# Parallel block: layer norm, 16-head attention, top-1 expert feed-forward, residual sum

A Trainium2 kernel in raw Bass, and a series of changes to it. Each change is traced through the code, then its result is given.

The kernel normalises 4096 rows, forms queries and keys as three bf16 parts stored in DRAM, and runs attention as 128 units of one head and 512 queries each. For each unit the tensor engine fills the PSUM `ring` for the row maxima, which the vector engine reduces, and fills `st` for the scores, which the scalar engine exponentiates into `probs`; the products with `v_unit` accumulate in `pv`. Pool splits the negated maxima into three parts, prepares values, scatters token numbers into expert slots and gathers rows for 23 expert blocks. The sync engine moves keys, queries, expert weights and results. Engines are ordered only by counting semaphores; on the sync and Pool engines many of the waits go through the helper `wait_alone`.

## The inputs

The reference program's inputs, by name, type and shape:

~~~text
L0_attn_x: float32 [1, 4096, 256]
L0_attn_Wqkv: float32 [256, 768]
L0_attn_bqkv: float32 [768]
L0_attn_Wout: float32 [256, 256]
L0_attn_bout: float32 [256]
L0_ffn_wr: float32 [256, 8]
L0_ffn_br: float32 [8]
L0_ffn_w1: float32 [8, 256, 1024]
L0_ffn_b1: float32 [8, 1024]
L0_ffn_w2: float32 [8, 1024, 256]
L0_ffn_b2: float32 [8, 256]
~~~

## The kernel

This version passes the check below. Parts that the changes do not touch are left out, as marked.

~~~python
import concourse.bass as bass
from concourse import mybir
from contextlib import ExitStack
F32 = mybir.dt.float32
BF16 = mybir.dt.bfloat16
I32 = mybir.dt.int32
ACT = mybir.ActivationFunctionType
ALU = mybir.AluOpType
X_AXIS = mybir.AxisListType.X
P = 128
S = 4096
E = 256
H = 16
D = E // H
KH = E // P
TILES = S // P
EPS = 1e-5
PARTS = 3
SPLIT_ROWS = 6 * D
SHIFT_ROWS = SPLIT_ROWS + PARTS
QB = 512
NQB = S // QB
UNITS = H * NQB
QT = QB // P
KT = S // P
KCHUNK = 1024
NKC = S // KCHUNK
CHUNKS = QT * NKC
ITEMS = CHUNKS + 1
BATCH = 8
NBATCH = KT // BATCH
PBUFS = 16
STBUFS = 3
VCOL = 32
KBUFS = 3
DMA = 16
QUERY_GROUPS = ((0, 3, 0), (3, 2, 1), (5, 1, 2))
KEY_GROUPS = ((0, 3, 0), (3, 2, 0), (5, 1, 0))
N_EXPERTS = 8
F = 1024
FT = F // P
RB = 256
RT = RB // P
BLOCKS = S // RB + N_EXPERTS - 1
SLOTS = BLOCKS * RB
COUNT_STEPS = S // RB
def wait(engine, sem, value):
    if not isinstance(value, int) or value > 0:
        engine.wait_ge(sem, value)
def wait_alone(engine, sem, value, turns):
    wait(engine, sem, value)
    engine.sem_inc(turns, 1)
def ring_base(step):
    return 0 if isinstance(step, int) and step == -2 else 33 + ITEMS * step
def build(nc, x, w_qk, w_vr, b_qk, b_vr, w_out, b_out, w1, b1, w2, b2,
          c_ident, c_identb, c_sel, c_before, c_ones, c_route, c_tokens, out):
    ctx = ExitStack()
    with ctx:
        def sb(name, shape, dtype=F32):
            return ctx.enter_context(nc.sbuf_tensor(name, shape, dtype))
        def sem(name):
            return ctx.enter_context(nc.semaphore(name))
        q_parts = nc.dram_tensor("q_parts", (H, PARTS, D, S), BF16).ap()
        k_parts = nc.dram_tensor("k_parts", (H, PARTS, D, S), BF16).ap()
        xn_rows = nc.dram_tensor("xn_rows", (S, E), F32).ap()
        slot_tokens = nc.dram_tensor("slot_tokens", (SLOTS, 1), I32).ap()
        y_rows = nc.dram_tensor("y_rows", (SLOTS, E), F32).ap()
# ... lines 68 to 143 left out
        ring = ctx.enter_context(nc.psum_tensor("ring", [P, 2, 2, 512], F32))
        st = ctx.enter_context(nc.psum_tensor("st", [P, STBUFS, 512], F32))
        pv = ctx.enter_context(nc.psum_tensor("pv", [P, 512], F32))
        def bank(n):
            return ring[:, n // 2, n % 2, :]
# ... lines 149 to 159 left out
        qk_f32_ready = sem("qk_f32_ready")
        qk_copied = sem("qk_copied")
        rest_ready = sem("rest_ready")
        part2_ready = sem("part2_ready")
        part3_ready = sem("part3_ready")
        stored = [sem(f"stored{n}") for n in range(2)]
        sp_turns = sem("sp_turns")
        pool_turns = sem("pool_turns")
        k_first = sem("k_first")
        k_loaded = sem("k_loaded")
        qm_loaded = [sem(f"qm_loaded{n}") for n in range(2)]
        qe_loaded = [sem(f"qe_loaded{n}") for n in range(2)]
        ones_ready = sem("ones_ready")
        ring_full = sem("ring_full")
        ring_free = sem("ring_free")
        st_ready = sem("st_ready")
# ... lines 176 to 201 left out
        gathered = [sem(f"gathered{n}") for n in range(2)]
        xgT_ready = sem("xgT_ready")
        xgT_copied = sem("xgT_copied")
        h_ready = sem("h_ready")
        gelu_done = sem("gelu_done")
        y_ready = sem("y_ready")
        y_copied = sem("y_copied")
        y_stored = [sem(f"y_stored{n}") for n in range(2)]
        y_back_ready = [sem(f"y_back_ready{c}") for c in range(4)]
        summed = sem("summed")
        xv = x.rearrange("(t p) e -> p t e", p=P)
        outv = out.rearrange("(t p) e -> p t e", p=P)
        CH = TILES // 4
        W_LOADS = 14
        W_BLOCK = 4 * DMA
        QK_LOADS = 3 * DMA
        QE_LOADS = 2 * QK_LOADS
        block = ctx.enter_context(nc.Block())
        @block.sync
        def _(sp):
            for c in range(4):
                sp.dma_start(x_sb[:, c * CH:(c + 1) * CH, :], xv[:, c * CH:(c + 1) * CH, :]).then_inc(x_loaded[c], 16)
            sp.dma_start(ident[:, :], c_ident).then_inc(w_loaded, 16)
            sp.dma_start(identb[:, :], c_identb).then_inc(w_loaded, 16)
            sp.dma_start(wvr_sb[:, :, :], w_vr.rearrange("(k p) n -> p k n", p=P)).then_inc(w_loaded, 16)
            sp.dma_start(bvr_sb[:, :], b_vr.partition_broadcast(P)).then_inc(w_loaded, 16)
            sp.dma_start(wqk_sb[:, :, :], w_qk.rearrange("(k p) n -> p k n", p=P)).then_inc(w_loaded, 16)
            sp.dma_start(bqk_sb[:, :], b_qk).then_inc(w_loaded, 16)
            sp.dma_start(sel[:, :], c_sel).then_inc(w_loaded, 16)
            sp.dma_start(wout_sb[:, :, :], w_out.rearrange("(k p) n -> p k n", p=P)).then_inc(w_loaded, 16)
            sp.dma_start(bout_sb[:, :], b_out.partition_broadcast(P)).then_inc(w_loaded, 16)
            sp.dma_start(before[:, :], c_before).then_inc(w_loaded, 16)
            sp.dma_start(ones[:, :], c_ones).then_inc(w_loaded, 16)
            sp.dma_start(route_c[:, :], c_route.partition_broadcast(P)).then_inc(w_loaded, 16)
            sp.dma_start(tokens[:, :], c_tokens).then_inc(w_loaded, 16)
            sp.dma_start(b1_all[:, :], b1).then_inc(w_loaded, 16)
            for c in range(4):
                sp.wait_ge(xn_ready, (c + 1) * CH)
                sp.dma_start(xn_rows.rearrange("(t p) e -> p t e", p=P)[:, c * CH:(c + 1) * CH, :],
                             xn[:, c * CH:(c + 1) * CH, :]).then_inc(xn_stored, 16)
            sp.wait_ge(zeroed, 1)
            sp.dma_start(slot_tokens.rearrange("(p c) o -> p (c o)", p=P), no_tokens[:, :]).then_inc(slots_zeroed, 16)
            def store_parts(nc_, mt):
                dst = (q_parts, q_parts, k_parts, k_parts)[mt]
                h0 = 8 * (mt % 2)
                wait_alone(sp, part3_ready, 4 * nc_ + mt + 1, sp_turns)
                for part in range(PARTS):
                    sp.dma_start(dst[h0:h0 + 8, part, :, bass.ds(nc_ * 512, 512)],
                                 qk_stage[:, mt % 2, part, :]).then_inc(stored[mt % 2], 16)
            with sp.Fori(0, S // 512) as nc_:
                for mt in range(4):
                    store_parts(nc_, mt)
            for n in range(2):
                wait(sp, stored[n], 16 * PARTS * 16)
            def load_keys(head, at, signal):
                for g, n, part in KEY_GROUPS:
                    sp.dma_start(keys[g * D:(g + n) * D, at:at + S],
                                 k_parts[head, part:part + n, :, :].rearrange("a d s -> (a d) s")).then_inc(signal, 16)
            def load_queries(unit, to, signal):
                src = q_parts[bass.ds((unit >> 3) & 15, 1), :, :, bass.ds((unit & 7) * QB, QB)]
                for g, n, part in QUERY_GROUPS:
                    one = src[:, part:part + 1, :, :].rearrange("h a d s -> (h a) d s")
                    sp.dma_start(to[g * D:(g + n) * D, :], one.to_broadcast([n, D, QB])).then_inc(signal, 16)
            load_keys(0, 0, k_first)
            load_queries(0, q_max[:, 0, :], qm_loaded[0])
            load_queries(1, q_max[:, 1, :], qm_loaded[1])
            load_keys(1, S, k_loaded)
            def step(i, t, keys_too=True, exp=True, ahead=True):
                s = 2 * i + t
                if keys_too:
                    wait_alone(sp, k_loaded, QK_LOADS + QK_LOADS * s, sp_turns)
                    wait_alone(sp, st_ready, KT * s, sp_turns)
                    eighth = (s & 7) * 512
                    slot = ((s >> 3) + 2) % KBUFS
                    for g, n, part in KEY_GROUPS:
                        sp.dma_start(keys[g * D:(g + n) * D, bass.ds(slot * S + eighth, 512)],
                                     k_parts[bass.ds(((s >> 3) + 2) & 15, 1), part:part + n, :, bass.ds(eighth, 512)]
                                     .rearrange("h a d s -> (h a d) s")).then_inc(k_loaded, 16)
                if exp:
                    wait_alone(sp, st_ready, KT * s, sp_turns)
                    load_queries(s + 1, q_exp[:, 1 - t, :], qe_loaded[1 - t])
                if ahead:
                    wait_alone(sp, ring_full, ring_base(s), sp_turns)
                    load_queries((s + 3) & 127, q_max[:, 1 - t, :], qm_loaded[1 - t])
                if exp:
                    at = CHUNKS // 2 if ahead or (isinstance(s, int) and s == -1) else 0
                    wait(sp, ring_free, ring_base(s) + at + 1)
                    for part in range(PARTS):
                        sp.dma_start(q_exp[SPLIT_ROWS + part:SPLIT_ROWS + part + 1, 1 - t, :]
                                     .rearrange("a (q c) -> a q c", q=QT),
                                     max_rows[part * QT:(part + 1) * QT, 1 - t, :]).then_inc(qe_loaded[1 - t], 16)
            wait(sp, ring_full, 16)
            load_queries(2, q_max[:, 0, :], qm_loaded[0])
            step(-1, 1, keys_too=False, ahead=False)
            step(0, 0)
            step(0, 1)
            with sp.Fori(1, TILES + 2) as i:
                step(i, 0)
                step(i, 1)
            sp.wait_ge(scattered, TILES * 16)
            sp.dma_start(slot_tok[:, :], slot_tokens.rearrange("(c p) o -> p (c o)", p=P),
                         allow_slow_non_contiguous=True).then_inc(slot_tok_loaded, 16)
            with sp.Fori(TILES + 2, 63) as i:
                step(i, 0)
                step(i, 1)
            step(63, 0, keys_too=False, ahead=False)
            wait(sp, k_loaded, QK_LOADS + QK_LOADS * 126)
            wait(sp, qm_loaded[0], QK_LOADS * 65)
            def load_expert(b, t):
                e = sp.value_load(block_expert[0:1, bass.ds(b, 1)], min_val=0, max_val=N_EXPERTS - 1)
                sp.dma_start(w1_sb[:, t, :, :], w1[bass.ds(e, 1), :, :, :].rearrange("x p k f -> (x p) k f")).then_inc(w_ready[t], 16)
                sp.dma_start(w2_sb[:, t, :, :], w2[bass.ds(e, 1), :, :, :].rearrange("x p f e -> (x p) f e")).then_inc(w_ready[t], 16)
                sp.dma_start(b1_sb[:, t, :], b1_all[:, bass.ds(e * FT, FT)]).then_inc(w_ready[t], 16)
                sp.dma_start(b2_sb[:, t, :], b2[bass.ds(e, 1), :].rearrange("x e -> (x e)").partition_broadcast(P)).then_inc(w_ready[t], 16)
            def expert_step(b, t, load=True):
                wait_alone(sp, y_copied, b + 1, sp_turns)
                sp.dma_start(y_rows[bass.ds(b * RB, RB), :].rearrange("(r p) e -> p r e", p=P), y_sb[:, t, :, :]).then_inc(y_stored[t], 16)
                if load:
                    load_expert(b + 2, t)
            sp.wait_ge(v_unit_ready, UNITS)
            load_expert(0, 0)
            load_expert(1, 1)
            with sp.Fori(0, (BLOCKS - 3) // 2) as i:
                expert_step(2 * i, 0)
                expert_step(2 * i + 1, 1)
            expert_step(BLOCKS - 3, 0)
            expert_step(BLOCKS - 2, 1, load=False)
            expert_step(BLOCKS - 1, 0, load=False)
            for c in range(4):
                wait(sp, summed, (c + 1) * CH)
                sp.dma_start(outv[:, c * CH:(c + 1) * CH, :], x_sb[:, c * CH:(c + 1) * CH, :]).then_inc(out_stored, 16)
            sp.wait_ge(out_stored, 64)
        @block.tensor
        def _(pe):
            pe.wait_ge(w_loaded, W_LOADS * 16)
            def value_tile(kt):
                wait(pe, tr_copied, kt // 2 + 1)
                wait(pe, v_copied, kt - 2)
                for k in range(KH):
                    last = nc.tensor.matmul(st[:, kt % STBUFS, 0:E + N_EXPERTS], xnT[:, k, kt * P:(kt + 1) * P],
                                            wvr_sb[:, k, :], start=(k == 0), stop=(k == KH - 1))
                last.then_inc(v_ready, 1)
# ... lines 344 to 356 left out
            def qk_item(c, mt):
                wait(pe, qk_copied, 4 * c + mt - 3)
                for k in range(KH):
                    last = nc.tensor.matmul(bank(mt), wqk_sb[:, k, mt * P:(mt + 1) * P],
                                            xnT[:, k, bass.ds(c * 512, 512)], start=(k == 0), stop=(k == KH - 1))
                last.then_inc(qk_ready, 1)
            for mt in range(4):
                qk_item(0, mt)
            with pe.Fori(1, S // 512) as c:
                for mt in range(4):
                    qk_item(c, mt)
            pe.wait_ge(qk_copied, 32)
            pe.wait_ge(v_copied, 32)
            pe.wait_ge(ones_ready, 3)
            pe.wait_ge(one_hot_ready, 1)
            oh = one_hot[:, :, :].rearrange("p t e -> p (t e)")
            nc.tensor.matmul(pv[:, 0:KT * N_EXPERTS], before[:, :], oh, start=True, stop=True)
            nc.tensor.matmul(pv[:, KT * N_EXPERTS:], ones[:, :], oh, start=True, stop=True).then_inc(ranks_ready, 1)
            def max_chunk(s, t, c, n, par, key0):
                wait(pe, ring_free, n - 1)
                qt, kc = c // NKC, c % NKC
                for half in range(2):
                    last = nc.tensor.matmul(ring[:, par, half, :], q_max[0:SPLIT_ROWS, t, qt * P:(qt + 1) * P],
                                            keys[0:SPLIT_ROWS, bass.ds(key0 + kc * KCHUNK + half * 512, 512)],
                                            start=True, stop=True)
                last.then_inc(ring_full, 1)
            def aux(s, n, par, maxima, sums):
                wait(pe, ring_free, n - 1)
                if sums:
                    wait(pe, pv_copied, s)
                    for qt in range(QT):
                        last = nc.tensor.matmul(ring[:, par, 0, qt * VCOL:qt * VCOL + D + 1],
                                                pv_sb[:, qt * P:(qt + 1) * P], sel[:, :], start=True, stop=True)
                if maxima:
                    wait(pe, parts_ready, s + 2)
                    last = nc.tensor.transpose(ring[:, par, 1, :].bitcast(BF16)[0:PARTS * QT, 0:P],
                                               max_parts[:, :], identb[:, :])
                last.then_inc(ring_full, 1)
            def pv_batch(s, t, b):
                wait(pe, exp_done, KT * s + BATCH * (b + 1))
                if b == 0:
                    wait(pe, ranks_copied, 1)
                    wait(pe, pv_copied, s)
                    wait(pe, v_unit_ready, s + 1)
                for j in range(BATCH * b, BATCH * (b + 1)):
                    c = 32 * (j % 4)
                    last = nc.tensor.matmul(pv[c:c + VCOL, :], v_unit[:, t, j, :], probs[:, j % PBUFS, :],
                                            start=(j < 4), stop=(j >= KT - 4))
                last.then_inc(pv_done, 1)
            def step(i, t, maxima=True, exp=True, prev=True, aux_max=True, aux_sum=True, base=None):
                s = 2 * i + t
                base = ring_base(s) if base is None else base
                has_aux = aux_max or aux_sum
                if maxima:
                    wait(pe, qm_loaded[t], QK_LOADS * (i + 2))
                    wait(pe, k_first, QK_LOADS)
                    wait(pe, k_loaded, QK_LOADS if isinstance(s, int) and s < 2 else QK_LOADS * s)
                    max_keys = (((s + 2) >> 3) % KBUFS) * S
                if exp:
                    exp_keys = ((s >> 3) % KBUFS) * S
                    wait(pe, qe_loaded[t], QE_LOADS * (i + 1))
                k = 0
                first = (base % 2) if isinstance(base, int) else (1 + t) % 2
                for j in range(KT):
                    if exp:
                        if j == 0:
                            wait(pe, exp_done, KT * s - 1)
                        elif j == 1:
                            wait(pe, exp_done, KT * s)
                        elif j > 2:
                            wait(pe, exp_done, KT * s + j - 2)
                        nc.tensor.matmul(st[:, j % STBUFS, :], keys[0:SHIFT_ROWS, bass.ds(exp_keys + j * P, P)],
                                         q_exp[0:SHIFT_ROWS, t, :], start=True, stop=True).then_inc(st_ready, 1)
                    if j == 16 and has_aux:
                        aux(s, base + k, (first + k) % 2, aux_max, aux_sum)
                        k += 1
                    if maxima and j % 2 == 1:
                        max_chunk(s, t, j // 2, base + k, (first + k) % 2, max_keys)
                        k += 1
                    if j == 4 and prev:
                        pv_batch(s - 1, 1 - t, NBATCH - 1)
                    if j in (12, 20, 28) and exp:
                        pv_batch(s, t, (j - 12) // BATCH)
# ... lines 440 to 446 left out
            END = ring_base(126)
# ... lines 448 to 451 left out
            def project(n):
                wait(pe, ot_copied, n + 1)
                wait(pe, proj_added, n - 1)
                for k in range(KH):
                    last = nc.tensor.matmul(bank(2 + n % 2)[:, 0:E], oT[:, n % 2, k, :], wout_sb[:, k, :],
                                            start=(k == 0), stop=(k == KH - 1))
                last.then_inc(proj_ready, 1)
# ... lines 459 to 468 left out
            def turn_block(b, t, i):
                wait(pe, gathered[t], RT * DMA * (i + 1))
                wait(pe, xgT_copied, b)
                for k in range(KH):
                    for r in range(RT):
                        last = nc.tensor.transpose(st[:, 0, (k * RT + r) * P:(k * RT + r + 1) * P],
                                                   xg[:, t, r, k * P:(k + 1) * P], ident[:, :])
                last.then_inc(xgT_ready, 1)
            def hidden(b, t, i):
                wait(pe, xgT_copied, b + 1)
                wait(pe, w_ready[t], W_BLOCK * (i + 1))
                for f in range(FT):
                    if f % 2 == 0:
                        wait(pe, gelu_done, (FT // 2) * (b - 1) + f // 2 + 1)
                    for k in range(KH):
                        last = nc.tensor.matmul(bank(f // 2)[:, (f % 2) * RB:(f % 2 + 1) * RB], w1_sb[:, t, k, f * P:(f + 1) * P],
                                                xgT[:, t, k, :], start=(k == 0), stop=(k == KH - 1))
                    if f % 2:
                        last.then_inc(h_ready, 1)
            def output(b, t):
                wait(pe, gelu_done, (FT // 2) * (b + 1))
                wait(pe, y_copied, b - 1)
                for r in range(RT):
                    for f in range(FT):
                        last = nc.tensor.matmul(st[:, 1 + t, r * E:(r + 1) * E], hT[:, t, f, r * P:(r + 1) * P],
                                                w2_sb[:, t, f, :], start=(f == 0), stop=(f == FT - 1))
                last.then_inc(y_ready, 1)
            def expert_step(i, t, ahead=True):
                b = 2 * i + t
                hidden(b, t, i)
                if ahead:
                    turn_block(b + 1, 1 - t, i + t)
                output(b, t)
            pe.wait_ge(proj_added, TILES)
            turn_block(0, 0, 0)
            expert_step(0, 0)
# ... lines 505 to 510 left out
        def _(act):
            for c in range(4):
                act.wait_ge(var_ready, c + 1)
                nc.scalar.activation(std[:, c * CH:(c + 1) * CH], var_eps[:, c * CH:(c + 1) * CH], ACT.Sqrt).then_inc(std_ready, 1)
            for n in range(TILES // 2):
                act.wait_ge(tr_ready, n + 1)
                nc.scalar.activation(xnT[:, :, n * 2 * P:(n + 1) * 2 * P],
                                     bank(n % 4).rearrange("p (k s) -> p k s", k=KH), ACT.Copy).then_inc(tr_copied, 1)
            def qk_item(c, mt):
                n = 4 * c + mt
                wait(act, qk_ready, n + 1)
                wait(act, rest_ready, n - 1)
                nc.scalar.activation(qk_f32[:, mt % 2, :], bank(mt), ACT.Identity, bias=bqk_sb[:, mt:mt + 1]).then_inc(qk_f32_ready, 1)
                wait(act, stored[mt % 2], 16 * PARTS * (2 * c + mt // 2))
                nc.scalar.activation(qk_stage[:, mt % 2, 0, :], bank(mt), ACT.Identity, bias=bqk_sb[:, mt:mt + 1]).then_inc(qk_copied, 1)
            act.wait_ge(w_loaded, W_LOADS * 16)
            for mt in range(4):
                qk_item(0, mt)
# ... lines 529 to 531 left out
            def copy_pv(s):
                wait(act, pv_done, NBATCH * s)
                if not (isinstance(s, int) and s < 2):
                    wait(act, ring_full, ring_base(s) - 8 if not (isinstance(s, int) and s > 126) else ring_base(126) + s - 126)
                nc.scalar.activation(pv_sb[:, :], pv[:, :], ACT.Copy).then_inc(pv_copied, 1)
            def step(i, t, prev=True):
                s = 2 * i + t
                for j in range(KT):
                    wait(act, st_ready, KT * s + j + 1)
                    wait(act, pv_done, NBATCH * s + j // BATCH - 1)
                    nc.scalar.activation(probs[:, j % PBUFS, :], st[:, j % STBUFS, :], ACT.Exp, scale=0.25).then_inc(exp_done, 1)
                    if j == 7 and prev:
                        copy_pv(s)
# ... lines 545 to 552 left out
            for n in range(TILES):
                act.wait_ge(ot_ready, n + 1)
                wait(act, proj_ready, n - 1)
                nc.scalar.activation(oT[:, n % 2, :, :].rearrange("p k s -> p (k s)"), bank(n % 2)[:, 0:KH * P], ACT.Copy).then_inc(ot_copied, 1)
            def expert_step(i, t):
                b = 2 * i + t
                wait(act, w_ready[t], W_BLOCK * (i + 1))
                wait(act, y_ready, b - 1)
                for f in range(FT):
                    if f % 2 == 0:
                        wait(act, h_ready, (FT // 2) * b + f // 2 + 1)
                    ins = nc.scalar.activation(hT[:, t, f, :], bank(f // 2)[:, (f % 2) * RB:(f % 2 + 1) * RB],
                                               ACT.Gelu, bias=b1_sb[:, t, f:f + 1])
                    if f % 2:
                        ins.then_inc(gelu_done, 1)
# ... lines 568 to 574 left out
        def _(dve):
            count = [0]
            def chained(ins):
                count[0] += 1
                ins.then_inc(vec, 1)
                dve.wait_ge(vec, count[0])
            def normalise(c):
                lo, hi = c * CH, (c + 1) * CH
                dve.wait_ge(std_ready, c + 1)
                chained(nc.vector.reciprocal(rstd[:, lo:hi], std[:, lo:hi]))
                chained(nc.vector.tensor_tensor(newton[:, lo:hi], rstd[:, lo:hi], rstd[:, lo:hi], ALU.mult))
                chained(nc.vector.tensor_tensor(newton2[:, lo:hi], newton[:, lo:hi], var_eps[:, lo:hi], ALU.mult))
                chained(nc.vector.tensor_scalar(newton[:, lo:hi], newton2[:, lo:hi], -0.5, 1.5, ALU.mult, ALU.add))
                chained(nc.vector.tensor_tensor(std[:, lo:hi], rstd[:, lo:hi], newton[:, lo:hi], ALU.mult))
                for n in range(lo, hi):
                    nc.vector.tensor_scalar(xn[:, n, :], x_sb[:, n, :], mean_var[:, n, 0:1], std[:, n:n + 1],
                                            ALU.subtract, ALU.mult).then_inc(xn_ready, 1)
            for c in range(4):
                lo, hi = c * CH, (c + 1) * CH
                dve.wait_ge(x_loaded[c], 16)
                for n in range(lo, hi):
                    ins = nc.vector.bn_stats(stats[:, n, :], x_sb[:, n, :])
# ... lines 597 to 607 left out
            normalise(3)
            dve.wait_ge(w_loaded, W_LOADS * 16)
            for kt in range(TILES):
                dve.wait_ge(v_ready, kt + 1)
# ... lines 612 to 615 left out
            def over_experts(a):
                return a.unsqueeze(2).to_broadcast([P, a.shape[1], N_EXPERTS])
            def over_rows(a, n):
                return a.unsqueeze(1).to_broadcast([P, n, N_EXPERTS])
# ... lines 620 to 623 left out
            chained(nc.vector.tensor_reduce(top[:, :], scan[:, 1, :, :], axis=X_AXIS, op=ALU.max))
            nc.vector.tensor_tensor(one_hot[:, :, :], over_rows(first_wins, KT), over_experts(top[:, :]), ALU.is_equal).then_inc(one_hot_ready, 1)
            def qk_item(c, mt):
                n = 4 * c + mt
                wait(dve, qk_f32_ready, n + 1)
                wait(dve, qk_copied, n + 1)
                wait(dve, part3_ready, n - 1)
                nc.vector.tensor_tensor(qk_rest[:, mt % 2, :], qk_f32[:, mt % 2, :], qk_stage[:, mt % 2, 0, :], ALU.subtract).then_inc(rest_ready, 1)
                wait(dve, rest_ready, n + 1)
                nc.vector.tensor_copy(qk_stage[:, mt % 2, 1, :], qk_rest[:, mt % 2, :]).then_inc(part2_ready, 1)
# ... lines 634 to 638 left out
            def max_chunk(c, n, par):
                wait(dve, ring_full, n + 1)
                nc.vector.tensor_reduce(chunk_max[:, c // NKC, c % NKC:c % NKC + 1], ring[:, par, :, :].rearrange("p a b -> p (a b)"),
                                        axis=X_AXIS, op=ALU.max).then_inc(ring_free, 1)
            def aux(s, t, n, par, maxima, sums):
                wait(dve, ring_full, n + 1)
                if maxima:
                    w = 1 - t
# ... lines 647 to 658 left out
                last.then_inc(ring_free, 1)
            def step(i, t, aux_max=True, aux_sum=True):
                s = 2 * i + t
                base = ring_base(s)
                first = (base % 2) if isinstance(base, int) else (1 + t) % 2
                k = 0
                wait(dve, neg_ready, s + 2)
                for c in range(CHUNKS):
                    if c == CHUNKS // 2 and (aux_max or aux_sum):
                        aux(s, t, base + k, (first + k) % 2, aux_max, aux_sum)
                        k += 1
                    max_chunk(c, base + k, (first + k) % 2)
                    k += 1
                wait(dve, ring_free, base + k)
                nc.vector.tensor_reduce(neg_max[:, t, :], chunk_max[:, :, :], axis=X_AXIS, op=ALU.max, negate=True).then_inc(neg_ready, 1)
            def route():
                rank, total = ranks[:, 0, :, :], ranks[:, 1, :, :]
# ... lines 676 to 700 left out
                chained(nc.vector.tensor_reduce(top[:, :], other, axis=X_AXIS, op=ALU.add))
                nc.vector.tensor_copy(slots[:, :], top[:, :]).then_inc(slots_ready, 1)
            dve.wait_ge(ranks_ready, 1)
            nc.vector.tensor_copy(ranks[:, :, :, :].rearrange("p a t e -> p (a t e)"), pv[:, :]).then_inc(ranks_copied, 1)
            step(-1, 0, aux_max=False, aux_sum=False)
            step(-1, 1, aux_sum=False)
            step(0, 0, aux_sum=False)
            step(0, 1)
            dve.wait_ge(ranks_copied, 1)
            route()
            with dve.Fori(1, 63) as i:
                step(i, 0)
                step(i, 1)
            END = ring_base(126)
# ... lines 715 to 718 left out
            for n in range(TILES):
                dve.wait_ge(proj_ready, n + 1)
                nc.vector.tensor_tensor(x_sb[:, n, :], bank(2 + n % 2)[:, 0:E], x_sb[:, n, :], ALU.add).then_inc(proj_added, 1)
            def turned(b, t):
                wait(dve, xgT_ready, b + 1)
                wait(dve, h_ready, (FT // 2) * (b - 1))
                nc.vector.tensor_copy(xgT[:, t, :, :].rearrange("p k r -> p (k r)"), st[:, 0, :]).then_inc(xgT_copied, 1)
            def expert_step(i, t, ahead=True):
                b = 2 * i + t
                if ahead:
                    turned(b + 1, 1 - t)
                wait(dve, y_stored[t], DMA * i)
                wait(dve, w_ready[t], W_BLOCK * (i + 1))
                wait(dve, y_ready, b + 1)
                nc.vector.tensor_tensor(y_sb[:, t, :, :], st[:, 1 + t, :].rearrange("p (r e) -> p r e", r=RT),
                                        b2_sb[:, t, :].unsqueeze(1).to_broadcast([P, RT, E]), ALU.add).then_inc(y_copied, 1)
            turned(0, 0)
            expert_step(0, 0)
            expert_step(0, 1)
            with dve.Fori(1, BLOCKS // 2) as i:
                expert_step(i, 0)
                expert_step(i, 1)
            expert_step(BLOCKS // 2, 0, ahead=False)
            for n in range(TILES):
                dve.wait_ge(y_back_ready[n // CH], 16 * CH)
                nc.vector.tensor_tensor(x_sb[:, n, :], x_sb[:, n, :], y_back[:, n, :], ALU.add).then_inc(summed, 1)
        @block.gpsimd
        def _(pool):
            nc.gpsimd.memset(no_tokens[:, :], 0).then_inc(zeroed, 1)
            pool.wait_ge(zeroed, 1)
            nc.gpsimd.memset(keys[SPLIT_ROWS:SHIFT_ROWS, :], 1.0).then_inc(ones_ready, 1)
            pool.wait_ge(ones_ready, 1)
            nc.gpsimd.memset(v_unit[:, :, :, D:D + 1], 1.0).then_inc(ones_ready, 1)
            pool.wait_ge(ones_ready, 2)
            nc.gpsimd.memset(v_unit[:, :, :, D + 1:VCOL], 0.0).then_inc(ones_ready, 1)
            def qk_item(c, mt):
                n = 4 * c + mt
                wait(pool, part2_ready, n + 1)
                nc.gpsimd.tensor_tensor(qk_stage[:, mt % 2, 2, :], qk_rest[:, mt % 2, :], qk_stage[:, mt % 2, 1, :], ALU.subtract).then_inc(part3_ready, 1)
            with pool.Fori(0, S // 512) as c:
                for mt in range(4):
                    qk_item(c, mt)
            pool.wait_ge(xn_ready, TILES)
            pool.wait_ge(w_loaded, W_LOADS * 16)
            def values(u, to):
                wait_alone(pool, pv_done, NBATCH * (u - 1), pool_turns)
                nc.gpsimd.tensor_copy(v_unit[:, to, :, 0:D], v_all[:, bass.ds((u >> 3) & 15, 1), :, :].rearrange("p h k d -> p (h k) d")).then_inc(v_unit_ready, 1)
            def step(i, t):
                u = 2 * i + t + 1
                wait_alone(pool, neg_ready, u + 1, pool_turns)
                nm = neg_max[:, 1 - t, :]
                p = [max_parts[:, n * QT:(n + 1) * QT] for n in range(PARTS)]
                nc.gpsimd.tensor_copy(p[0], nm).then_inc(pool_own, 1)
                wait(pool, pool_own, 3 * u + 1)
                nc.gpsimd.tensor_tensor(rest[:, 0, :], nm, p[0], ALU.subtract).then_inc(pool_own, 1)
                wait_alone(pool, pool_own, 3 * u + 2, pool_turns)
                nc.gpsimd.tensor_copy(p[1], rest[:, 0, :]).then_inc(pool_own, 1)
                wait(pool, pool_own, 3 * u + 3)
                nc.gpsimd.tensor_tensor(p[2], rest[:, 0, :], p[1], ALU.subtract).then_inc(parts_ready, 1)
                values(u, 1 - t)
            pool.wait_ge(v_copied, TILES)
            step(-1, 1)
            step(0, 0)
            step(0, 1)
            pool.wait_ge(slots_ready, 1)
            pool.wait_ge(slots_zeroed, 16)
            with pool.Fori(1, TILES + 1) as i:
                step(i, 0)
                step(i, 1)
                wait_alone(pool, scattered, DMA * (i - 1), pool_turns)
                nc.gpsimd.tensor_copy(slot_now[:, :], slots[:, bass.ds(i - 1, 1)]).then_inc(now_ready, 1)
                nc.gpsimd.tensor_copy(token_now[:, :], tokens[:, bass.ds(i - 1, 1)]).then_inc(now_ready, 1)
                wait_alone(pool, now_ready, 2 * i, pool_turns)
                nc.gpsimd.indirect_dma_start(out=slot_tokens, out_offset=bass.IndirectOffsetOnAxis(ap=slot_now[:, :], axis=0),
                                             in_=token_now[:, :], in_offset=None).then_inc(scattered, 16)
                tile_n = x_sb[:, bass.ds(i - 1, 1), :].rearrange("p n e -> p (n e)")
                nc.gpsimd.tensor_tensor(tile_n, tile_n, bout_sb[:, :], ALU.add).then_inc(bias_added, 1)
            with pool.Fori(TILES + 1, 63) as i:
                step(i, 0)
                step(i, 1)
            step(63, 0)
            def gather(i, t):
                b = 2 * i + t
                wait_alone(pool, xgT_ready, b - 1, pool_turns)
                wait_alone(pool, gathered[t], RT * DMA * i, pool_turns)
                nc.gpsimd.tensor_copy(gather_now[:, t, :], slot_tok[:, bass.ds(b * RT, RT)]).then_inc(gather_ready, 1)
                wait_alone(pool, gather_ready, b + 1, pool_turns)
                for r in range(RT):
                    nc.gpsimd.indirect_dma_start(out=xg[:, t, r, :], out_offset=None, in_=xn_rows,
                                                 in_offset=bass.IndirectOffsetOnAxis(ap=gather_now[:, t, r:r + 1], axis=0)).then_inc(gathered[t], 16)
            pool.wait_ge(slot_tok_loaded, 16)
            pool.wait_ge(pv_done, NBATCH * UNITS)
            gather(0, 0)
            gather(0, 1)
            with pool.Fori(1, BLOCKS // 2) as i:
                gather(i, 0)
                gather(i, 1)
            gather(BLOCKS // 2, 0)
            pool.wait_ge(y_stored[0], DMA * (BLOCKS // 2 + 1))
            pool.wait_ge(y_stored[1], DMA * (BLOCKS // 2))
            for n in range(TILES):
                nc.gpsimd.indirect_dma_start(out=y_back[:, n, :], out_offset=None, in_=y_rows,
                                             in_offset=bass.IndirectOffsetOnAxis(ap=slots[:, n:n + 1], axis=0)).then_inc(y_back_ready[n // CH], 16)
def kernel(**inputs):
    import numpy as np
    import concourse.bacc as bacc
    from concourse.bass_utils import run_bass_kernel_spmd
    a = {n: np.asarray(v) for n, v in inputs.items()}
    wqkv = a["L0_attn_Wqkv"].reshape(E, H, 3, D)
    bqkv = a["L0_attn_bqkv"].reshape(H, 3, D)
    sel = np.zeros((P, D + 1), np.float32)
    for p in range(P):
        if p % VCOL <= D:
            sel[p, p % VCOL] = 1
    import ml_dtypes
    arrays = {
        "x": a["L0_attn_x"].reshape(S, E),
        "w_qk": np.concatenate([wqkv[:, :, n, :].reshape(E, E) for n in (0, 1)], axis=1),
        "w_vr": np.concatenate([wqkv[:, :, 2, :].reshape(E, E), a["L0_ffn_wr"]], axis=1),
        "b_qk": np.ascontiguousarray(np.concatenate([bqkv[:, n, :].reshape(E) for n in (0, 1)]).reshape(4, P).T),
        "b_vr": np.concatenate([bqkv[:, 2, :].reshape(E), a["L0_ffn_br"]]),
        "w_out": a["L0_attn_Wout"],
        "b_out": a["L0_attn_bout"],
        "w1": a["L0_ffn_w1"].reshape(N_EXPERTS, KH, P, F).transpose(0, 2, 1, 3),
        "b1": a["L0_ffn_b1"].reshape(N_EXPERTS * FT, P).T,
        "w2": a["L0_ffn_w2"].reshape(N_EXPERTS, FT, P, E).transpose(0, 2, 1, 3),
        "b2": a["L0_ffn_b2"],
        "c_ident": np.eye(P, dtype=np.float32),
        "c_identb": np.eye(P, dtype=ml_dtypes.bfloat16),
        "c_sel": sel,
        "c_before": np.triu(np.ones((P, P), np.float32), 1),
        "c_ones": np.ones((P, P), np.float32),
        "c_route": np.concatenate([np.tile(RB * np.arange(COUNT_STEPS), N_EXPERTS), N_EXPERTS - np.arange(N_EXPERTS),
                                   np.arange(BLOCKS)]).astype(np.float32),
        "c_tokens": np.arange(S, dtype=np.int32).reshape(TILES, P).T,
    }
    arrays = {n: np.ascontiguousarray(v) for n, v in arrays.items()}
    nc = bacc.Bacc("TRN2", target_bir_lowering=False, num_devices=1)
    args = [nc.dram_tensor(n, v.shape, mybir.dt.from_np(v.dtype), kind="ExternalInput").ap() for n, v in arrays.items()]
    out = nc.dram_tensor("out", (S, E), F32, kind="ExternalOutput").ap()
    build(nc, *args, out)
    r = run_bass_kernel_spmd(nc, [arrays], core_ids=[0])
    return r.results[0]["out"].reshape(1, S, E)
~~~

## The check

Each version is built for the chip and then run in the instruction-level simulator with its race detector on. The run must end, and the outputs must be finite and agree with the reference within bounds. A version can fail by a data race (a PSUM bank conflict among them), a semaphore race, a deadlock, NaN or inf, wrong values, a read of memory that it has not written, or a refusal by the build. The simulator fills memory that was never written with NaN and refuses most reads of bytes that still belong to an earlier tile.

## Change 1, to the kernel above

~~~diff
--- before.py
+++ after.py
@@ -785,10 +785,10 @@
             with pool.Fori(1, TILES + 1) as i:
                 step(i, 0)
                 step(i, 1)
-                wait_alone(pool, scattered, DMA * (i - 1), pool_turns)
+                wait_alone(pool, scattered, DMA * (i - 1), ones_ready)
                 nc.gpsimd.tensor_copy(slot_now[:, :], slots[:, bass.ds(i - 1, 1)]).then_inc(now_ready, 1)
                 nc.gpsimd.tensor_copy(token_now[:, :], tokens[:, bass.ds(i - 1, 1)]).then_inc(now_ready, 1)
-                wait_alone(pool, now_ready, 2 * i, pool_turns)
+                wait_alone(pool, now_ready, 2 * i, ones_ready)
                 nc.gpsimd.indirect_dma_start(out=slot_tokens, out_offset=bass.IndirectOffsetOnAxis(ap=slot_now[:, :], axis=0),
                                              in_=token_now[:, :], in_offset=None).then_inc(scattered, 16)
                 tile_n = x_sb[:, bass.ds(i - 1, 1), :].rearrange("p n e -> p (n e)")
@@ -799,10 +799,10 @@
             step(63, 0)
             def gather(i, t):
                 b = 2 * i + t
-                wait_alone(pool, xgT_ready, b - 1, pool_turns)
-                wait_alone(pool, gathered[t], RT * DMA * i, pool_turns)
+                wait_alone(pool, xgT_ready, b - 1, ones_ready)
+                wait_alone(pool, gathered[t], RT * DMA * i, ones_ready)
                 nc.gpsimd.tensor_copy(gather_now[:, t, :], slot_tok[:, bass.ds(b * RT, RT)]).then_inc(gather_ready, 1)
-                wait_alone(pool, gather_ready, b + 1, pool_turns)
+                wait_alone(pool, gather_ready, b + 1, ones_ready)
                 for r in range(RT):
                     nc.gpsimd.indirect_dma_start(out=xg[:, t, r, :], out_offset=None, in_=xn_rows,
                                                  in_offset=bass.IndirectOffsetOnAxis(ap=gather_now[:, t, r:r + 1], axis=0)).then_inc(gathered[t], 16)
~~~

The change makes the `wait_alone` calls around the token scatter and in `gather` increment `ones_ready` instead of `pool_turns`. Two things are to be checked: whether the tensor engine's wait for `ones_ready` at 3 can be met only by the three `memset` increments, and whether the waits on `scattered`, `now_ready`, `gathered` and `gather_ready` still hold back the instructions after them.

Three `memset` calls at the head of the gpsimd block bring `ones_ready` to 3. The new increments lie in `pool.Fori(1, TILES + 1)` and in `gather`, both after `pool.wait_ge(slots_ready, 1)`. The vector engine raises `slots_ready` at the end of `route()`, behind `dve.wait_ge(ranks_ready, 1)`, and the tensor engine raises `ranks_ready` on a matmul that follows `pe.wait_ge(ones_ready, 3)`. That wait has therefore passed before the first new increment can happen, so only the memsets can meet it. Pool's own waits for 1 and 2 also come earlier in its stream.

`wait_alone` still runs `wait(engine, sem, value)` before its increment, on the same engine. At trip i, `scattered` at 16 * (i - 1) covers every earlier scatter before `slot_now` is rewritten, and `now_ready` at 2 * i covers both copies. In `gather`, 32 * i on `gathered[t]` covers both earlier gathers of each block of that parity, and b + 1 on `gather_ready` covers the index copy. Only the semaphore raised afterwards differs.

Verdict: it passes the check.

Result: the version passed the check.

## Change 2, on top of change 1

~~~diff
--- before.py
+++ after.py
@@ -47,9 +47,9 @@
 def wait(engine, sem, value):
     if not isinstance(value, int) or value > 0:
         engine.wait_ge(sem, value)
-def wait_alone(engine, sem, value, turns):
+def wait_alone(engine, sem, value, done, done_at=1):
     wait(engine, sem, value)
-    engine.sem_inc(turns, 1)
+    engine.wait_ge(done, done_at)
 def ring_base(step):
     return 0 if isinstance(step, int) and step == -2 else 33 + ITEMS * step
 def build(nc, x, w_qk, w_vr, b_qk, b_vr, w_out, b_out, w1, b1, w2, b2,
@@ -163,8 +163,6 @@
         part2_ready = sem("part2_ready")
         part3_ready = sem("part3_ready")
         stored = [sem(f"stored{n}") for n in range(2)]
-        sp_turns = sem("sp_turns")
-        pool_turns = sem("pool_turns")
         k_first = sem("k_first")
         k_loaded = sem("k_loaded")
         qm_loaded = [sem(f"qm_loaded{n}") for n in range(2)]
@@ -207,7 +205,7 @@
         y_ready = sem("y_ready")
         y_copied = sem("y_copied")
         y_stored = [sem(f"y_stored{n}") for n in range(2)]
-        y_back_ready = [sem(f"y_back_ready{c}") for c in range(4)]
+        y_back_ready = sem("y_back_ready")
         summed = sem("summed")
         xv = x.rearrange("(t p) e -> p t e", p=P)
         outv = out.rearrange("(t p) e -> p t e", p=P)
@@ -244,7 +242,7 @@
             def store_parts(nc_, mt):
                 dst = (q_parts, q_parts, k_parts, k_parts)[mt]
                 h0 = 8 * (mt % 2)
-                wait_alone(sp, part3_ready, 4 * nc_ + mt + 1, sp_turns)
+                wait_alone(sp, part3_ready, 4 * nc_ + mt + 1, x_loaded[0], 16)
                 for part in range(PARTS):
                     sp.dma_start(dst[h0:h0 + 8, part, :, bass.ds(nc_ * 512, 512)],
                                  qk_stage[:, mt % 2, part, :]).then_inc(stored[mt % 2], 16)
@@ -269,8 +267,8 @@
             def step(i, t, keys_too=True, exp=True, ahead=True):
                 s = 2 * i + t
                 if keys_too:
-                    wait_alone(sp, k_loaded, QK_LOADS + QK_LOADS * s, sp_turns)
-                    wait_alone(sp, st_ready, KT * s, sp_turns)
+                    wait_alone(sp, k_loaded, QK_LOADS + QK_LOADS * s, k_first, QK_LOADS)
+                    wait_alone(sp, st_ready, KT * s, k_first, QK_LOADS)
                     eighth = (s & 7) * 512
                     slot = ((s >> 3) + 2) % KBUFS
                     for g, n, part in KEY_GROUPS:
@@ -278,10 +276,10 @@
                                      k_parts[bass.ds(((s >> 3) + 2) & 15, 1), part:part + n, :, bass.ds(eighth, 512)]
                                      .rearrange("h a d s -> (h a d) s")).then_inc(k_loaded, 16)
                 if exp:
-                    wait_alone(sp, st_ready, KT * s, sp_turns)
+                    wait_alone(sp, st_ready, KT * s, k_first, QK_LOADS)
                     load_queries(s + 1, q_exp[:, 1 - t, :], qe_loaded[1 - t])
                 if ahead:
-                    wait_alone(sp, ring_full, ring_base(s), sp_turns)
+                    wait_alone(sp, ring_full, ring_base(s), k_first, QK_LOADS)
                     load_queries((s + 3) & 127, q_max[:, 1 - t, :], qm_loaded[1 - t])
                 if exp:
                     at = CHUNKS // 2 if ahead or (isinstance(s, int) and s == -1) else 0
@@ -314,7 +312,7 @@
                 sp.dma_start(b1_sb[:, t, :], b1_all[:, bass.ds(e * FT, FT)]).then_inc(w_ready[t], 16)
                 sp.dma_start(b2_sb[:, t, :], b2[bass.ds(e, 1), :].rearrange("x e -> (x e)").partition_broadcast(P)).then_inc(w_ready[t], 16)
             def expert_step(b, t, load=True):
-                wait_alone(sp, y_copied, b + 1, sp_turns)
+                wait_alone(sp, y_copied, b + 1, k_first, QK_LOADS)
                 sp.dma_start(y_rows[bass.ds(b * RB, RB), :].rearrange("(r p) e -> p r e", p=P), y_sb[:, t, :, :]).then_inc(y_stored[t], 16)
                 if load:
                     load_expert(b + 2, t)
@@ -740,7 +738,7 @@
                 expert_step(i, 1)
             expert_step(BLOCKS // 2, 0, ahead=False)
             for n in range(TILES):
-                dve.wait_ge(y_back_ready[n // CH], 16 * CH)
+                dve.wait_ge(y_back_ready, 16 * (n + 1))
                 nc.vector.tensor_tensor(x_sb[:, n, :], x_sb[:, n, :], y_back[:, n, :], ALU.add).then_inc(summed, 1)
         @block.gpsimd
         def _(pool):
@@ -761,17 +759,17 @@
             pool.wait_ge(xn_ready, TILES)
             pool.wait_ge(w_loaded, W_LOADS * 16)
             def values(u, to):
-                wait_alone(pool, pv_done, NBATCH * (u - 1), pool_turns)
+                wait_alone(pool, pv_done, NBATCH * (u - 1), ones_ready)
                 nc.gpsimd.tensor_copy(v_unit[:, to, :, 0:D], v_all[:, bass.ds((u >> 3) & 15, 1), :, :].rearrange("p h k d -> p (h k) d")).then_inc(v_unit_ready, 1)
             def step(i, t):
                 u = 2 * i + t + 1
-                wait_alone(pool, neg_ready, u + 1, pool_turns)
+                wait_alone(pool, neg_ready, u + 1, ones_ready)
                 nm = neg_max[:, 1 - t, :]
                 p = [max_parts[:, n * QT:(n + 1) * QT] for n in range(PARTS)]
                 nc.gpsimd.tensor_copy(p[0], nm).then_inc(pool_own, 1)
                 wait(pool, pool_own, 3 * u + 1)
                 nc.gpsimd.tensor_tensor(rest[:, 0, :], nm, p[0], ALU.subtract).then_inc(pool_own, 1)
-                wait_alone(pool, pool_own, 3 * u + 2, pool_turns)
+                wait_alone(pool, pool_own, 3 * u + 2, ones_ready)
                 nc.gpsimd.tensor_copy(p[1], rest[:, 0, :]).then_inc(pool_own, 1)
                 wait(pool, pool_own, 3 * u + 3)
                 nc.gpsimd.tensor_tensor(p[2], rest[:, 0, :], p[1], ALU.subtract).then_inc(parts_ready, 1)
@@ -818,7 +816,7 @@
             pool.wait_ge(y_stored[1], DMA * (BLOCKS // 2))
             for n in range(TILES):
                 nc.gpsimd.indirect_dma_start(out=y_back[:, n, :], out_offset=None, in_=y_rows,
-                                             in_offset=bass.IndirectOffsetOnAxis(ap=slots[:, n:n + 1], axis=0)).then_inc(y_back_ready[n // CH], 16)
+                                             in_offset=bass.IndirectOffsetOnAxis(ap=slots[:, n:n + 1], axis=0)).then_inc(y_back_ready, 16)
 def kernel(**inputs):
     import numpy as np
     import concourse.bacc as bacc
~~~

The change makes `wait_alone` follow its wait on `sem` with a wait on an already reached semaphore, removes `sp_turns` and `pool_turns`, and merges the four `y_back_ready` semaphores into one. Two things are to be checked: whether `y_back_ready` at `16 * (n + 1)` means that `y_back[:, n, :]` has landed, and whether every `done` semaphore reaches `done_at` without needing what its call holds back.

Pool issues 32 indirect DMAs into `y_back`, with no wait between them, and each adds 16 to the single `y_back_ready`. The vector engine reads `y_back[:, n, :]` once the count reaches `16 * (n + 1)`, which is 16 for n = 0. The Trainium skill's "DMA: Bandwidth & Descriptors" page says that each of the 16 DMA engines posts its own +1, that the engines finish independently, and that DMAs in flight on one semaphore can fill each other's count.

Let fifteen engines finish gather 0, giving 15, and one of them finish its share of gather 1, giving 16. The wait passes while the sixteenth engine's rows of `y_back[:, 0, :]` have not landed, and the add puts stale bytes into `x_sb`. The count does not identify the gather, on the chip as well.

The `done` waits are harmless. `x_loaded[0]` gets 16 from the sync engine's first DMA, `k_first` gets 48 from three loads issued before any `step`, and Pool has already waited for `ones_ready`. The fault is the merged count.

Verdict: it fails with a semaphore race.

Result: the version failed with a semaphore race.

~~~text
SemaphoreRace: DVE (I-5314) waits for semaphore $168 y_back_ready >= 16, which can be met by Pool (I-5750) (incremented it to 16) and also by Pool (I-5792) (incremented it to 240): on hardware the wait may pass after either.
~~~

## Change 3, to the kernel above

~~~diff
--- before.py
+++ after.py
@@ -771,7 +771,7 @@
                 nc.gpsimd.tensor_copy(p[0], nm).then_inc(pool_own, 1)
                 wait(pool, pool_own, 3 * u + 1)
                 nc.gpsimd.tensor_tensor(rest[:, 0, :], nm, p[0], ALU.subtract).then_inc(pool_own, 1)
-                wait_alone(pool, pool_own, 3 * u + 2, pool_turns)
+                wait_alone(pool, pool_own, 3 * u + 2, ones_ready)
                 nc.gpsimd.tensor_copy(p[1], rest[:, 0, :]).then_inc(pool_own, 1)
                 wait(pool, pool_own, 3 * u + 3)
                 nc.gpsimd.tensor_tensor(p[2], rest[:, 0, :], p[1], ALU.subtract).then_inc(parts_ready, 1)
~~~

The change makes one `wait_alone` call in the Pool `step`, the one on `pool_own` at `3 * u + 2`, increment `ones_ready` instead of `pool_turns`. Two things are to be checked: whether the tensor engine's wait for `ones_ready` at 3 can be met only by the three `memset` increments, and whether the copy into `p[1]` still waits for the write of `rest`.

The three `memset` calls bring `ones_ready` to 3, and Pool's own waits for 1 and 2 stand among them. The new increment first runs in Pool's `step(-1, 1)`, where u is 0, after that step's wait for `neg_ready` at 1. The vector engine raises `neg_ready` at the end of its `step(-1, 0, ...)`, which follows `dve.wait_ge(ranks_ready, 1)`. The tensor engine raises `ranks_ready` on a matmul issued after `pe.wait_ge(ones_ready, 3)`. So that wait has passed before Pool can add a fourth count, and only the memsets can satisfy it. The later increments, one per step, come after the first.

Each Pool step adds three to `pool_own`: the copy into `p[0]` brings it to 3 * u + 1, the subtraction into `rest` to 3 * u + 2, the copy into `p[1]` to 3 * u + 3. `wait_alone` runs `wait(engine, sem, value)` first, so the copy into `p[1]` is issued only once `rest` is written. The increment after the wait takes no part in that order.

Verdict: it passes the check.

Result: the version passed the check.
